# A change to a kernel

A Trainium2 kernel in raw Bass. Each change is traced through the code before it is run; then its result is given, and at the end why.

## The inputs

From the reference program:

~~~python
kernel_name = 'mk_lm_tower_d1_tok_ids2048_r4_551424'
~~~

The reference program's inputs, by name, type and shape:

~~~text
x: int32 [4, 512]
L0_tok_W: float32 [32000, 512]
L0_tok_delta_values: float32 [32768]
L0_tok_token_indices: int32 [64]
L0_attn_norm_w: float32 [512]
L0_attn_in_proj_w: float32 [6448, 512]
L0_attn_conv_w: float32 [3072, 4]
L0_attn_conv_b: float32 [3072]
L0_attn_dt_bias: float32 [48]
L0_attn_A_log: float32 [48]
L0_attn_D_param: float32 [48]
L0_attn_inner_norm_w: float32 [3072]
L0_attn_out_proj_w: float32 [512, 3072]
L0_attn_conv_state: float32 [1, 3072, 3]
L0_attn_ssm_state: float32 [1, 48, 128, 64]
L0_ffn_w1: float32 [2048, 512]
L0_ffn_g1: float32 [512]
L0_ffn_w2: float32 [2048, 512]
L0_ffn_g2: float32 [512]
L0_ffn_w3: float32 [512, 2048]
L0_ffn_g3: float32 [2048]
~~~

## The kernel

This version passes the check below. Parts that the changes do not touch are left out, as marked.

~~~python
from contextlib import ExitStack
import numpy as np
import concourse.bass as bass
from concourse import mybir
F32 = mybir.dt.float32
F32R = mybir.dt.float32r
BF16 = mybir.dt.bfloat16
I32 = mybir.dt.int32
ALU = mybir.AluOpType
ACT = mybir.ActivationFunctionType
AX = mybir.AxisListType
P = 128
VOCAB, DIM, TRAINED = 32000, 512, 64
BATCH, SEQ = 4, 512
TOKENS = BATCH * SEQ
TILES = TOKENS // P
KT = DIM // P
HEADS, HEAD, STATE, TAPS = 48, 64, 128, 4
INNER = HEADS * HEAD
GH = 4
GC = GH * HEAD
GROUPS = HEADS // GH
GT = GC // P
CHUNKS = SEQ // P
SLOTS = BATCH * CHUNKS
# ... lines 26 to 31 left out
def newton_rsqrt(eng, sem, count, y, v, t, steps=3):
# ... lines 33 to 44 left out
def embed(nc, d, k):
    with ExitStack() as ctx:
        def sb(name, shape, dt=F32):
            return ctx.enter_context(nc.sbuf_tensor(name, shape, dt))
        def sem(name):
            return ctx.enter_context(nc.semaphore(name))
        id_row = k["b_tok"][0:TRAINED, :, :].rearrange("p t c -> p (t c)").bitcast(I32)
        row_f = k["c_t"][0:TRAINED, :]
        row_wrap = k["cb"][0:TRAINED, :, :].rearrange("p t c -> p (t c)")
# ... lines 54 to 58 left out
        tok = sb("tok", [TRAINED, 1], I32)
        tok_f = sb("tok_f", [TRAINED, 1])
        tok_wrap = sb("tok_wrap", [TRAINED, 1])
        delta = sb("delta", [TRAINED, DIM])
        delta_rest = sb("delta_rest", [TRAINED, DIM])
        delta_parts = sb("delta_parts", [TRAINED, 3, DIM], BF16)
        norm_row = sb("norm_row", [P, DIM])
        stats = sb("stats", [P, TILES, 6])
        mv = sb("mv", [P, TILES, 2])
        names = ("var", "rstd", "ms", "rrms", "tmp_c", "shift")
        var, rstd, ms, rrms, tmp, shift = (sb(n, [P, TILES]) for n in names)
        x1 = sb("x1", [P, 4, DIM])
        resid = sb("resid", [P, 2, DIM])
# ... lines 72 to 78 stand in the diff
        bcd_loaded, bcd_hi_done, stats_ready = sem("em_bcd"), sem("em_bcdhi"), sem("em_stats")
        added, x1_ready, resid_ready, xs_ready = sem("em_added"), sem("em_x1"), sem("em_resid"), sem("em_xs")
        resid_stored = [sem(f"em_stored{i}") for i in range(2)]
        xt_done, hi_done, lo_done = sem("em_xt"), sem("em_hi"), sem("em_lo")
        w_loaded = [sem(f"em_w{i}") for i in range(2)]
        w_summed = sem("em_wsum")
        h0 = k["acc"]
        n_w = 3 * HIDDEN * DIM // P // WCOLS
        QT = TILES // 4
        block = ctx.enter_context(nc.Block())
        @block.sync
        def _(sp):
            sp.dma_start(id_col[:, :], d["id_col"]).then_inc(loaded, 16)
            sp.dma_start(tok[:, :], d["tok"]).then_inc(loaded, 16)
            sp.dma_start(id_row, d["id_row"].partition_broadcast(TRAINED)).then_inc(loaded, 16)
            sp.dma_start(delta[:, :], d["delta"]).then_inc(loaded, 16)
            sp.dma_start(norm_row[:, :], d["norm_w"].partition_broadcast(P)).then_inc(loaded, 16)
            sp.dma_start(k["ident"][:, :], d["ident"]).then_inc(loaded, 16)
# ... lines 97 to 124 left out
        def _(act):
            act.wait_ge(bcd_loaded, 16)
            act.activation(k["bcd_hi"][:, :, :], k["bcd_raw"][:, :, :], ACT.Identity).then_inc(bcd_hi_done, 1)
            def sizes(n):
                act.wait_ge(w_loaded[n % 2], 16 * (n // 2 + 1))
                act.activation(w_raw[:, n % 2, :], w_raw[:, n % 2, :], ACT.Abs,
                               accum_out=k["w_sum"][:, n:n + 1]).then_inc(w_summed, 1)
            def normalised(t):
                if t >= 4:
                    act.wait_ge(xs_ready, t - 3)
                    act.wait_ge(resid_ready, t - 3)
                act.activation(x1[:, t % 4, :], h0[:, t, :], ACT.Identity, scale=rstd[:, t:t + 1],
                               bias=shift[:, t:t + 1]).then_inc(x1_ready, 1)
# ... lines 138 to 151 stand in the diff
        def _(pe):
            pe.wait_ge(hit_ready, 1)
            for t in range(TILES):
                if t >= 4:
                    pe.wait_ge(added, t - 3)
                for i in range(3):
                    last = pe.matmul(p_delta[t % 4][:, :], hit[:, t * P:(t + 1) * P], delta_parts[:, i, :],
                                     start=(i == 0), stop=(i == 2))
# ... lines 160 to 169 stand in the diff
        def _(dve):
            n = 0
            def link(ins):
                nonlocal n
                n += 1
                ins.then_inc(chain, 1)
                dve.wait_ge(chain, n)
            def wrapped(f, wrap, ints):
                link(dve.tensor_copy(f, ints))
                link(dve.tensor_scalar(wrap, f, 0.0, float(VOCAB), ALU.is_lt, ALU.mult))
                link(dve.tensor_tensor(f, f, wrap, ALU.add))
            dve.wait_ge(loaded, 6 * 16)
            wrapped(col_f[:, :], col_wrap[:, :], id_col[:, :])
# ... lines 183 to 201 left out
                    dve.bn_stats(stats[:, t - 1, :], h0[:, t - 1, :]).then_inc(chain, 1)
                    n += 1
            dve.wait_ge(added, TILES)
            link(dve.bn_stats(stats[:, TILES - 1, :], h0[:, TILES - 1, :]))
            for t in range(TILES):
                dve.bn_aggr(mv[:, t, :], stats[:, t, :]).then_inc(chain, 1)
            n += TILES
            dve.wait_ge(chain, n)
            link(dve.tensor_scalar(var[:, :], mv[:, :, 1], EPS_NORM, None, ALU.add))
            n = newton_rsqrt(dve, chain, n, rstd[:, :], var[:, :], tmp[:, :])
            link(dve.tensor_tensor(ms[:, :], rstd[:, :], rstd[:, :], ALU.mult))
            link(dve.tensor_tensor(ms[:, :], ms[:, :], mv[:, :, 1], ALU.mult))
            link(dve.tensor_scalar(ms[:, :], ms[:, :], EPS_RMS, None, ALU.add))
# ... lines 215 to 231 stand in the diff
        def sb(name, shape, dt=F32):
            return ctx.enter_context(nc.sbuf_tensor(name, shape, dt))
        def sem(name):
            return ctx.enter_context(nc.semaphore(name))
        TC = TILES * HEADS
        w_hi, w_lo = k["bcd_hi"], k["bcd_lo"]
        b_t = sb("b_t", [P, TOKENS])
        dt_pre = sb("dt_pre", [HEADS, TOKENS])
        soft = sb("soft", [HEADS, TOKENS])
        cum = sb("cum", [HEADS, TOKENS])
        cum_hi = sb("cum_hi", [HEADS, TOKENS], F32R)
        cum_lo = sb("cum_lo", [HEADS, TOKENS], F32R)
        cum_tok = sb("cum_tok", [P, TC])
        tri = sb("tri", [P, P])
        pick_last = sb("pick_last", [P, P])
# ... lines 247 to 253 stand in the diff
        cols_f = soft[0:10, 2 * GH * P:2 * GH * P + 2 * P].rearrange("r (n c) -> r n c", n=2)
        p_proj = [ctx.enter_context(nc.psum_tensor(f"p_bcd{i}", [P, SEQ], F32)) for i in range(2)]
        p_cb = ctx.enter_context(nc.psum_tensor("p_cb", [P, 4, P], F32))
        p_bt = ctx.enter_context(nc.psum_tensor("p_bt", [P, 4, P], F32))
        p_ct = [ctx.enter_context(nc.psum_tensor(f"p_ct{i}", [P, 512], F32)) for i in range(2)]
        p_cq = [ctx.enter_context(nc.psum_tensor(f"p_cq{i}", [P, 512], F32)) for i in range(2)]
        HC = TC // 2
        loaded, biases = sem("bd_loaded"), sem("bd_biases")
        proj_done, evicted_a, evicted_v = sem("bd_proj"), sem("bd_eva"), sem("bd_evv")
        steps_a, steps_v, consts = sem("bd_sa"), sem("bd_sv"), sem("bd_consts")
        cb_done, cb_masked, bt_done, bt_copied = sem("bd_cb"), sem("bd_cbm"), sem("bd_bt"), sem("bd_btc")
        cum_ready, hi_ready, lo_ready, stored = sem("bd_cum"), sem("bd_hi"), sem("bd_lo"), sem("bd_stored")
        ct_done, tok_ready, cq_done, diff_ready = sem("bd_ct"), sem("bd_tok"), sem("bd_cq"), sem("bd_diff")
        keep_in, zeroed = sem("bd_keep"), sem("bd_zero")
        sizes, mean_done, ln_in, ln_done = sem("bd_sizes"), sem("bd_mean"), sem("bd_lnin"), sem("bd_ln")
        block = ctx.enter_context(nc.Block())
        @block.sync
        def _(sp):
# ... lines 272 to 278 stand in the diff
                sp.dma_start(to, of).then_inc(loaded, 16)
            sp.wait_ge(steps_v, 1)
            sp.dma_start(dt_pre[:, :], d["keep"].partition_broadcast(HEADS)).then_inc(keep_in, 16)
            sp.wait_ge(hi_ready, 1)
            sp.dma_start(d["cum"][0], cum_hi[:, :].bitcast(F32)).then_inc(stored, 16)
            sp.wait_ge(lo_ready, 1)
            sp.dma_start(d["cum"][1], cum_lo[:, :].bitcast(F32)).then_inc(stored, 16)
            sp.wait_ge(stored, 32)
        @block.gpsimd
        def _(pool):
            pool.memset(k["acc"][:, :, :], 0.0).then_inc(zeroed, 1)
        @block.tensor
        def _(pe):
            def project(n, b, j):
# ... lines 293 to 295 left out
                for w, x in ((w_hi, k["x_hi"]), (w_hi, k["x_lo"]), (w_lo, k["x_hi"])):
                    for c in range(KT):
                        last = pe.matmul(p_proj[n % 2][:, :], w[:, c, j * P:(j + 1) * P],
                                         x[:, c, b * SEQ:(b + 1) * SEQ], start=(i == 0), stop=(i == 3 * KT - 1))
                        i += 1
                last.then_inc(proj_done, 1)
# ... lines 302 to 308 left out
            for b in range(BATCH):
                for j in range(2):
                    project(BATCH + 2 * b + j, b, j)
                if b == 1:
                    pe.wait_ge(cum_ready, 1)
                    for t in range(TILES):
                        h, c = t // (TILES // 2), t % (TILES // 2)
                        last = pe.transpose(p_ct[h][:, c * HEADS:(c + 1) * HEADS], cum[:, t * P:(t + 1) * P],
                                            k["ident"][0:HEADS, 0:HEADS])
                    last.then_inc(ct_done, 1)
# ... lines 319 to 323 left out
                for q in range(CHUNKS):
                    at = slice((b * CHUNKS + q) * P, (b * CHUNKS + q + 1) * P)
                    last = pe.matmul(p_cb[:, q, :], b_t[:, at], k["c_t"][:, at], start=True, stop=True)
                last.then_inc(cb_done, 1)
                for q in range(CHUNKS):
                    at = slice((b * CHUNKS + q) * P, (b * CHUNKS + q + 1) * P)
                    last = pe.transpose(p_bt[:, q, :], b_t[:, at], k["ident"][:, :])
                last.then_inc(bt_done, 1)
            pe.wait_ge(tok_ready, 2)
            pe.wait_ge(ln_in, 1)
            for h in range(2):
                last = pe.matmul(p_cq[h][:, 0:HC], pick_last[:, :], cum_tok[:, h * HC:(h + 1) * HC],
                                 start=True, stop=True)
            last.then_inc(cq_done, 1)
        @block.scalar
        def _(act):
            act.wait_ge(biases, 2 * 16)
            act.activation(neg_a[:, :], a_log[:, :], ACT.Exp).then_inc(steps_a, 1)
            for b in range(BATCH):
                at = slice(b * SEQ, (b + 1) * SEQ)
                act.wait_ge(proj_done, b + 1)
# ... lines 345 to 351 stand in the diff
            act.wait_ge(steps_a, 3)
            act.activation(soft[:, :], soft[:, :], ACT.Ln, bias=1.0).then_inc(steps_a, 1)
            act.wait_ge(ln_in, 1)
            act.activation(k["ath"][:, :], den[:, :], ACT.Ln).then_inc(ln_done, 1)
            for b in range(BATCH):
                act.wait_ge(proj_done, BATCH + 2 * b + 1)
                act.activation(b_t[:, b * SEQ:(b + 1) * SEQ], p_proj[0][:, :], ACT.Identity).then_inc(evicted_a, 1)
                if b == 1:
                    act.wait_ge(cum_ready, 1)
                    act.activation(cum_hi[:, :], cum[:, :], ACT.Identity).then_inc(hi_ready, 1)
                act.wait_ge(bt_done, b + 1)
                act.activation(k["b_tok"][:, b * CHUNKS:(b + 1) * CHUNKS, :], p_bt[:, :, :], ACT.Identity
                               ).then_inc(bt_copied, 1)
                if b == 1:
                    act.wait_ge(tok_ready, 2)
                    act.activation(k["e_cum"][:, :], cum_tok[:, :], ACT.Exp)
            act.wait_ge(cq_done, 1)
            for h in range(2):
                act.activation(k["e_all"][:, h * HC:(h + 1) * HC], p_cq[h][:, 0:HC], ACT.Exp).then_inc(steps_a, 1)
            act.wait_ge(diff_ready, 2)
# ... lines 372 to 380 stand in the diff
                              ).then_inc(sizes, 1)
            dve.wait_ge(mean_done, 1)
            dve.tensor_scalar(s3[:, :], p_cq[0][:, 0:3], 1.0 / (HIDDEN * DIM), None, ALU.mult).then_inc(sizes, 1)
            dve.wait_ge(sizes, 2)
            dve.tensor_scalar(k["inv3"][:, :], s3[:, :], EPS_BIT, None, ALU.add).then_inc(sizes, 1)
            dve.tensor_scalar(den[:, :], s3[:, :], -1.0, 1.0, ALU.mult, ALU.add).then_inc(sizes, 1)
            dve.wait_ge(sizes, 4)
            dve.reciprocal(k["inv3"][:, :], k["inv3"][:, :])
            dve.reciprocal(den[:, :], den[:, :]).then_inc(sizes, 1)
            dve.wait_ge(sizes, 5)
            dve.scalar_tensor_tensor(out=den[:, :], in0=s3[:, :], scalar=1.0, in1=den[:, :],
                                     op0=ALU.add, op1=ALU.mult).then_inc(ln_in, 1)
            dve.wait_ge(ln_done, 1)
# ... lines 394 to 400 left out
            def mask_cb(b):
                dve.wait_ge(cb_done, b + 1)
                dve.tensor_tensor(k["cb"][:, b * CHUNKS:(b + 1) * CHUNKS, :], p_cb[:, :, :],
                                  tri[:, :].unsqueeze(1).to_broadcast([P, CHUNKS, P]), ALU.mult
# ... lines 405 to 429 left out
def mixer(nc, d, k):
    with ExitStack() as ctx:
        def sb(name, shape, dt=F32):
            return ctx.enter_context(nc.sbuf_tensor(name, shape, dt))
        def sem(name):
            return ctx.enter_context(nc.semaphore("mx_" + name))
        stage = sb("stage", [P, 2, DIM])
        wi_hi = sb("wi_hi", [P, 2 * GT, KT, P], F32R)
        wi_lo = sb("wi_lo", [P, 2 * GT, KT, P], F32R)
# ... lines 439 to 441 left out
        d_now = sb("d_now", [P, GH])
        all_now = sb("all_now", [P, TILES, GH])
# ... lines 444 to 448 left out
        m_t = sb("m_t", [P, 2, GH, P])
        x_dec = sb("x_dec", [P, GH, HEAD])
        xd = sb("xd", [P, GH, HEAD])
        y = sb("y", [P, 2, GC])
        h_first = sb("h_first", [P, GH, HEAD])
        h_next = sb("h_next", [P, GH, HEAD])
        h_dec = sb("h_dec", [P, GH, HEAD])
# ... lines 456 to 459 left out
        def bank(name, shape):
            return ctx.enter_context(nc.psum_tensor(name, shape, F32))
        p_proj = [bank(f"p_proj{i}", [P, SEQ]) for i in range(2)]
        p_d = bank("p_d", [P, GH, P])
        p_y = bank("p_y", [P, 2, GH, HEAD])
        p_s = bank("p_s", [P, 512])
        p_yt = bank("p_yt", [P, 512])
        p_xt = bank("p_xt", [P, CHUNKS, P])
        p_o = bank("p_o", [P, DIM])
        raw_in = [sem(f"raw_in{i}") for i in range(2)]
        rows_in = [sem(f"rows_in{i}") for i in range(2)]
        h_in = sem("h_in")
        w_hi_done, w_lo_done = sem("w_hi"), sem("w_lo")
        par_done = sem("par")
        tables_done = sem("tables")
        proj_done = sem("proj")
        raw_done, tap_done = sem("raw"), sem("tap")
        conv_done = sem("conv")
# ... lines 478 to 484 stand in the diff
        sq_done, o_done, acc_done = sem("sq"), sem("o"), sem("acc")
        def wait(eng, s, per_group, g, local, unit=1):
            v = count(per_group, g, local)
            if isinstance(v, int) and v <= 0:
                return
            eng.wait_ge(s, v * unit)
        def exists(g, slot):
            return not isinstance(g, int) or 0 <= g * SLOTS + slot < GROUPS * SLOTS
        def groups(eng, body):
            for s in range(-4, SLOTS):
                body(0, s)
            with eng.Fori(1, GROUPS - 1) as g:
                for s in range(SLOTS):
                    body(g, s)
            for s in range(SLOTS + 2):
# ... lines 500 to 506 left out
        block = ctx.enter_context(nc.Block())
        @block.sync
        def _(sp):
# ... lines 510 to 512 left out
            def load_rows(g, s):
                wait(sp, d_done, 16, g, s - 1)
                at = slice((s % SLOTS) * P, (s % SLOTS + 1) * P)
                gg = g + s // SLOTS
                heads = bass.ds(gg * GH, GH)
                sp.dma_start(k["rows"][0:2, s % 2, :].bitcast(F32).rearrange("r (h t) -> r h t", h=GH),
                             d["cum"][:, heads, at]).then_inc(rows_in[s % 2], 16)
                for part in range(2):
                    sp.dma_start(k["cols"][2 + part * GH:2 + (part + 1) * GH, s % 2, :].bitcast(F32),
                                 d["cum"][part, heads, at]).then_inc(rows_in[s % 2], 16)
            def body(g, s):
# ... lines 524 to 534 left out
                if s in (4, 5, 8, 9) and exists(g, SLOTS):
                    j = (4, 5, 8, 9).index(s)
                    load_weights(g, j + 2, d["w_in"][g + 1, j])
                if s == 14 and exists(g, SLOTS):
# ... lines 539 to 543 left out
        def _(pe):
            def split_products(out, w_hi, w_lo, x_hi, x_lo, order=(0, 1, 2)):
                n = len(w_hi)
                for p, k_th in enumerate(order):
                    w, x = ((w_hi, x_hi), (w_hi, x_lo), (w_lo, x_hi))[k_th]
                    for c in range(n):
                        last = pe.matmul(out, w[c], x[c], start=(p == 0 and c == 0),
                                         stop=(p == 2 and c == n - 1))
                return last
            def body(g, s):
                if exists(g, s + 4):
                    i, j, is_x = kind(s)
                    b = i % BATCH
                    if i % BATCH == 0:
                        wait(pe, w_lo_done, 6, g, (6 if i else 0) + j + 1)
                    if is_x:
                        wait(pe, z_done, 8, g, x_count(i - 1, j))
                    else:
                        wait(pe, raw_done, 8, g, x_count(i, j - GT))
                        wait(pe, tap_done, 8, g, x_count(i, j - GT))
                    at = slice(b * SEQ, (b + 1) * SEQ)
                    split_products(p_proj[j % 2][:, :],
                                   [wi_hi[:, j, c, :] for c in range(KT)], [wi_lo[:, j, c, :] for c in range(KT)],
# ... lines 567 to 580 stand in the diff
                    if s == 2:
                        wait(pe, w_lo_done, 6, g, 6)
                    o = s % 2
                    split_products(p_o[:, :], [g_hi[:, o, c, :] for c in range(GT)],
                                   [g_lo[:, o, c, :] for c in range(GT)],
                                   [wo_hi[:, c, :] for c in range(GT)], [wo_lo[:, c, :] for c in range(GT)]
                                   ).then_inc(o_done, 1)
                i, q = s // CHUNKS, s % CHUNKS
                if exists(g, s):
                    wait(pe, y_done, 16, g, s)
                    if q == 0:
                        state = h_first
                        if i == 0:
# ... lines 594 to 598 left out
                    at = slice((s % SLOTS) * P, (s % SLOTS + 1) * P)
                    pe.matmul(p_y[:, 1, :, :], k["c_t"][:, at], state[:, :, :], start=True, stop=True)
                    wait(pe, m_done, 16, g, s + 1)
                    for h in range(GH):
                        last = pe.matmul(p_y[:, 0, h, :], m_t[:, s % 2, h, :],
                                         x_tok[:, i % 2, q, h * HEAD:(h + 1) * HEAD], start=True, stop=True)
                    last.then_inc(y_mm, 1)
                if q >= 2 and exists(g, s + 4):
# ... lines 607 to 609 left out
                    for c in range(CHUNKS):
                        last = pe.transpose(p_xt[:, c, :], conv[:, j, c * P:(c + 1) * P], k["ident"][:, :])
                    last.then_inc(xt_done, 1)
                if q < CHUNKS - 1 and exists(g, s):
                    wait(pe, xdec_done, 12, g, state_count(i, q))
                    wait(pe, h_done, 12, g, state_count(i, q) - 1)
                    pe.matmul(p_s[:, 0:GC], k["b_tok"][:, s % SLOTS, :],
                              x_dec[:, :, :].rearrange("p h c -> p (h c)"), start=True, stop=True
                              ).then_inc(s_done, 1)
                if exists(g, s - 1):
                    wait(pe, y_done, 16, g, s)
                    wait(pe, gate_done, 16, g, s - 1)
                    for c in range(GT):
                        last = pe.transpose(p_yt[:, c * P:(c + 1) * P], y[:, (s - 1) % 2, c * P:(c + 1) * P],
                                            k["ident"][:, :])
                    last.then_inc(yt_done, 1)
            groups(pe, body)
        @block.scalar
        def _(act):
            def weight_hi(g, n):
                wait(act, raw_in[n % 2], 3, g, (4 + n) // 2 + 1, 16)
                if n < 2:
                    wait(act, o_done, 16, g, 0)
                    wait(act, par_done, 2, g, 2)
                    act.activation(wo_hi[:, n, :], stage[:, n % 2, :], ACT.Identity,
                                   scale=half[:, 6 * n + 5:6 * n + 6]).then_inc(w_hi_done, 1)
                else:
                    wait(act, proj_done, 16, g, 12 + n - 2 + 1)
                    act.activation(wi_hi[:, n - 2, :, :].rearrange("p c m -> p (c m)"), stage[:, n % 2, :],
                                   ACT.Identity).then_inc(w_hi_done, 1)
            def body(g, s):
# ... lines 641 to 643 left out
                if exists(g, s - 2):
                    wait(act, gate_done, 16, g, s - 1)
                    wait(act, o_done, 16, g, s - 3)
                    act.activation(g_hi[:, s % 2, :, :], gate[:, :, :], ACT.Identity).then_inc(ghi_done, 1)
                if exists(g, s - 1):
# ... lines 649 to 651 left out
                    at = ((s - 1) % SLOTS) * GROUPS + gg
# ... lines 653 to 655 left out
                if exists(g, s + 4):
                    wait(act, proj_done, 16, g, 4 * i + j + 1)
                    if is_x:
                        wait(act, conv_done, 24, g, 3 * x_count(i - 1, j))
                        act.activation(pad[:, j, TAPS - 1:], p_proj[j % 2][:, :], ACT.Identity).then_inc(raw_done, 1)
                        wait(act, par_done, 2, g, 2 * (i // BATCH) + 2)
                        wait(act, xt_done, 8, g, x_count(i - 1, j))
                        act.activation(conv[:, j, :], p_proj[j % 2][:, :], ACT.Identity,
                                       bias=half[:, 6 * j + 4:6 * j + 5], scale=half[:, 6 * j + 3:6 * j + 4]
                                       ).then_inc(tap_done, 1)
                    else:
                        wait(act, gate_done, 16, g, 4 * (i - 1))
                        act.activation(z2[:, i % 2, j - GT, :], p_proj[j % 2][:, :], ACT.Tanh, scale=0.5
                                       ).then_inc(zth_done, 1)
# ... lines 670 to 676 stand in the diff
                    act.activation(th_x[:, :], conv[:, j - 1, :], ACT.Tanh).then_inc(xth_done, 1)
                if s == 1:
                    for n in range(2):
                        weight_hi(g, n)
                i, q = s // CHUNKS, s % CHUNKS
                if q >= 2 and exists(g, s + 4):
                    j = q - 2
                    wait(act, xt_done, 8, g, x_count(i + 1, j))
                    wait(act, y_mm, 16, g, 4 * i)
                    wait(act, xd_done, 16, g, 4 * i)
                    wait(act, xdec_done, 12, g, 3 * i)
                    act.activation(x_tok[:, (i + 1) % 2, :, j * P:(j + 1) * P], p_xt[:, :, :], ACT.Identity
                                   ).then_inc(xtok_done, 1)
                if 8 <= s < 12 and exists(g, SLOTS):
# ... lines 691 to 693 left out
        def _(dve):
# ... lines 695 to 709 left out
            def tables(g):
                dve.tensor_copy(d_now[:, :], k["d_row"][:, bass.ds(g * GH, GH)]).then_inc(tables_done, 1)
                dve.tensor_copy(all_now[:, :, :], k["e_all"][:, :].rearrange("p (t h) -> p t h", h=HEADS)
                                [:, :, bass.ds(g * GH, GH)]).then_inc(tables_done, 1)
            def per_head(e, t, g):
                return e[:, bass.ds(g * GH + t * HEADS, GH)].unsqueeze(2).to_broadcast([P, GH, HEAD])
            def body(g, s):
# ... lines 717 to 732 left out
                if q < CHUNKS - 1 and exists(g, s):
                    wait(dve, xtok_done, 8, g, x_count(i, GT - 1))
                    wait(dve, s_done, 12, g, state_count(i, q) - 1)
                    dve.tensor_tensor(x_dec[:, :, :],
                                      x_tok[:, i % 2, q, :].rearrange("p (h c) -> p h c", h=GH),
                                      per_head(k["e_rest"], s % SLOTS, g), ALU.mult).then_inc(xdec_done, 1)
# ... lines 739 to 748 left out
                if s > -4 and exists(g, s + 3):
                    if is_x:
                        n = x_count(i, j)
                        wait(dve, raw_done, 8, g, n)
                        wait(dve, par_done, 2, g, 2 * (i // BATCH) + 2)
                        wait(dve, tap_done, 8, g, n)
                        for tap in range(TAPS - 1):
                            wait(dve, conv_done, 24, g, 3 * (n - 1) + tap)
                            dve.scalar_tensor_tensor(out=conv[:, j, :], in0=pad[:, j, tap:tap + SEQ],
                                                     scalar=half[:, 6 * j + tap:6 * j + tap + 1], in1=conv[:, j, :],
                                                     op0=ALU.mult, op1=ALU.add).then_inc(conv_done, 1)
                    else:
                        n = x_count(i, j - GT)
                        wait(dve, zth_done, 8, g, n)
                        dve.scalar_tensor_tensor(out=z2[:, i % 2, j - GT, :], in0=z2[:, i % 2, j - GT, :], scalar=1.0,
                                                 in1=p_proj[j % 2][:, :], op0=ALU.add, op1=ALU.mult
                                                 ).then_inc(z_done, 1)
                if exists(g, s + 1):
                    wait(dve, e_done, 16, g, s + 2)
                    dve.tensor_tensor(m_t[:, (s + 1) % 2, :, :], m_t[:, (s + 1) % 2, :, :],
                                      k["cb"][:, (s + 1) % SLOTS, :].unsqueeze(1).to_broadcast([P, GH, P]), ALU.mult
                                      ).then_inc(m_done, 1)
                i, q = s // CHUNKS, s % CHUNKS
                yv = y[:, s % 2, :].rearrange("p (h c) -> p h c", h=GH)
                if exists(g, s):
                    t = s % SLOTS
                    wait(dve, y_mm, 16, g, s + 1)
                    wait(dve, yt_done, 16, g, s - 1)
                    wait(dve, sq_done, 16, g, s - 1)
                    dve.tensor_tensor(yv, p_y[:, 1, :, :], per_head(k["e_cum"], t, g), ALU.mult
                                      ).then_inc(ys_done, 1)
                    if q < CHUNKS - 1:
                        wait(dve, s_done, 12, g, state_count(i, q))
                        wait(dve, hdec_done, 12, g, state_count(i, q))
                        dve.tensor_tensor(h_next[:, :, :], h_dec[:, :, :],
                                          p_s[:, 0:GC].rearrange("p (h c) -> p h c", h=GH), ALU.add
                                          ).then_inc(h_done, 1)
                if exists(g, s - 2):
                    wait(dve, o_done, 16, g, s - 1)
                    t = (s - 2) % SLOTS
# ... lines 789 to 793 left out
                if 8 <= s < 12 and exists(g, SLOTS):
                    weight_lo(g, s - 6)
                if s == 15 and exists(g, SLOTS):
                    tables(g + 1)
                if s == 10 and exists(g, SLOTS):
# ... lines 799 to 803 left out
        def _(pool):
            def per_head(e):
                return e.unsqueeze(2).to_broadcast([P, GH, HEAD])
            def body(g, s):
                if not exists(g, s) or s < 0:
                    return
                i, q, t = s // CHUNKS, s % CHUNKS, s % SLOTS
# ... lines 811 to 814 left out
                pool.tensor_tensor(xd[:, :, :], x_tok[:, i % 2, q, :].rearrange("p (h c) -> p h c", h=GH),
# ... lines 816 to 828 left out
                yv = y[:, s % 2, :].rearrange("p (h c) -> p h c", h=GH)
                pool.tensor_tensor(yv, yv, xd[:, :, :], ALU.add).then_inc(yx_done, 1)
            groups(pool, body)
def ffn(nc, d, k):
    with ExitStack() as ctx:
        def sb(name, shape, dt=F32):
            return ctx.enter_context(nc.sbuf_tensor(name, shape, dt))
        def sem(name):
            return ctx.enter_context(nc.semaphore("ff_" + name))
# ... lines 838 to 842 left out
        tern = sb("tern", [P, 3, KT * HIDDEN], BF16)
# ... lines 844 to 856 left out
        q_t = sb("q_t", [P, 2, 2 * KT, P], BF16)
# ... lines 858 to 867 left out
        def bank(name, shape, dt=F32):
            return ctx.enter_context(nc.psum_tensor(name, shape, dt))
        p1 = [bank(f"p_w1_{i}", [P, DIM]) for i in range(2)]
        p2 = [bank(f"p_w2_{i}", [P, DIM]) for i in range(2)]
        p_q = bank("p_q", [P, 2 * KT, P], BF16)
        p_h = [bank(f"p_h{i}", [P, HH, P], BF16) for i in range(2)]
        p_o = bank("p_out", [P, DIM])
        loaded, first = sem("loaded"), sem("first")
# ... lines 876 to 887 left out
        def wait(eng, s, per_tile, t, local=0, unit=1):
            g, k_th = t
            value = (2 * per_tile * unit) * g + (per_tile * k_th + local) * unit
            if isinstance(value, int) and value <= 0:
                return
            eng.wait_ge(s, value)
# ... lines 894 to 907 left out
        block = ctx.enter_context(nc.Block())
        @block.sync
        def _(sp):
# ... lines 911 to 914 left out
            for n in range(2):
                sp.dma_start(g12[:, n, :], d["g12"][n].partition_broadcast(P)).then_inc(loaded, 16)
            sp.dma_start(g3[:, :], d["g3"].partition_broadcast(P)).then_inc(loaded, 16)
# ... lines 918 to 937 left out
        def _(pe):
            def turn_inputs(t):
                wait(pe, q12_done, 2, t, 2)
                wait(pe, qtc_done, 1, t)
                for w in range(2):
                    for c in range(KT):
                        last = pe.transpose(p_q[:, w * KT + c, :], q12[:, w, c * P:(c + 1) * P], k["ident_b"][:, :])
                last.then_inc(qt_done, 1)
            def turn_hidden(t, half):
                wait(pe, q3_done, 1, t, 1)
                wait(pe, htc_done, 2, t, half - 1)
                for c in range(HH):
                    at = (half * HH + c) * P
                    last = pe.transpose(p_h[half][:, c, :], q3[:, at:at + P], k["ident_b"][:, :])
                last.then_inc(ht_done, 1)
            def up(t, n):
                wait(pe, qtc_done, 1, t, 1)
                wait(pe, h_done, NQ, t, n - 1)
                for w, p in ((0, p1), (1, p2)):
                    for c in range(KT):
                        at = c * HIDDEN + n * DIM
                        last = pe.matmul(p[n % 2][:, :], q_t[:, t[1] % 2, w * KT + c, :], tern[:, w, at:at + DIM],
                                         start=(c == 0), stop=(c == KT - 1))
                last.then_inc(w12_done, 1)
            def down(t):
                wait(pe, res_done, 1, t)
                for c in range(HT):
                    if c % HH == 0:
                        wait(pe, htc_done, 2, t, 1 + c // HH)
                    last = pe.matmul(p_o[:, :], q3_t[:, c, :], tern[:, 2, c * DIM:(c + 1) * DIM],
                                     start=(c == 0), stop=(c == HT - 1))
                last.then_inc(o_done, 1)
# ... lines 970 to 986 left out
        def _(act):
            def squashed(i):
                act.wait_ge(raw_in[i % 2], 16 * (i // 2 + 1))
                act.activation(raw[:, i % 2, :], raw[:, i % 2, :], ACT.Tanh,
                               scale=k["inv3"][:, i // per_w:i // per_w + 1]).then_inc(tanh_done, 1)
# ... lines 992 to 1010 left out
            def body(t):
                back = tile(t, -2)
                for n in range(NQ):
                    if exists(t):
# ... lines 1015 to 1017 left out
                        act.activation(sw[:, n % 2, :], p1[n % 2][:, :], ACT.Silu,
                                       scale=deq12[:, t[1] % 2, 0:1]).then_inc(sw_done, 1)
# ... lines 1020 to 1040 left out
        def _(pool):
            pool.wait_ge(loaded, 3 * 16)
# ... lines 1043 to 1053 left out
        def _(dve):
# ... lines 1055 to 1093 left out
            dve.wait_ge(loaded, 3 * 16)
# ... lines 1095 to 1221 left out
def build(nc, d):
    d = dict(d)
    d["resid"] = nc.dram_tensor("resid_scratch", [TILES, P, DIM], F32, kind="Internal").ap()
    d["cum"] = nc.dram_tensor("cum_scratch", [2, HEADS, TOKENS], F32, kind="Internal").ap()
    with ExitStack() as ctx:
        def sb(name, shape, dt=F32):
            return ctx.enter_context(nc.sbuf_tensor(name, shape, dt))
        TC = TILES * HEADS
        k = {
# ... lines 1231 to 1236 left out
            "ident_b": sb("ident_b", [P, P], BF16),
        }
        with ExitStack() as inner:
            def sbi(name, shape, dt=F32):
                return inner.enter_context(nc.sbuf_tensor(name, shape, dt))
            k.update({
                "x_hi": sbi("x_hi", [P, KT, TOKENS], F32R),
                "x_lo": sbi("x_lo", [P, KT, TOKENS], F32R),
                "b_tok": sbi("b_tok", [P, TILES, P]),
                "c_t": sbi("c_t", [P, TOKENS]),
                "cb": sbi("cb", [P, TILES, P]),
                "e_cum": sbi("e_cum", [P, TC]),
                "e_all": sbi("e_all", [P, TC]),
# ... lines 1250 to 1256 stand in the diff
            with ExitStack() as early:
                for name, dt in (("bcd_raw", F32), ("bcd_hi", F32R), ("bcd_lo", F32R)):
                    k[name] = early.enter_context(nc.sbuf_tensor(name, [P, KT, 3 * P], dt))
                embed(nc, d, k)
                decays(nc, d, k)
            mixer(nc, d, k)
        ffn(nc, d, k)
def layouts(x, L0_tok_W, L0_tok_delta_values, L0_tok_token_indices, L0_attn_norm_w, L0_attn_in_proj_w,
            L0_attn_conv_w, L0_attn_conv_b, L0_attn_dt_bias, L0_attn_A_log, L0_attn_D_param,
            L0_attn_inner_norm_w, L0_attn_out_proj_w, L0_attn_conv_state, L0_attn_ssm_state,
            L0_ffn_w1, L0_ffn_g1, L0_ffn_w2, L0_ffn_g2, L0_ffn_w3, L0_ffn_g3):
    c = np.ascontiguousarray
    w = np.asarray(L0_attn_in_proj_w)
    turned = c(w.T).reshape(KT, P, w.shape[0]).transpose(1, 0, 2)
    z, xc = turned[:, :, :INNER], turned[:, :, INNER:2 * INNER]
    w_in = np.stack([xc.reshape(P, KT, GROUPS, GT, P), z.reshape(P, KT, GROUPS, GT, P)], 3)
    w_in = w_in.transpose(2, 3, 4, 0, 1, 5).reshape(GROUPS, 2 * GT, P, KT * P)
    at = 2 * INNER
    w_bcd = np.concatenate([turned[:, :, at:at + 2 * STATE], turned[:, :, at + 2 * STATE:],
                            turned[:, :, :P - HEADS]], 2)
    per_channel = np.concatenate([np.asarray(L0_attn_conv_w), np.asarray(L0_attn_conv_b)[:, None],
                                  np.asarray(L0_attn_inner_norm_w)[:, None]], 1)
    params = np.concatenate([per_channel.reshape(GROUPS, GT, P, 6).transpose(2, 0, 1, 3).reshape(P, GROUPS, 12),
                             np.asarray(L0_attn_conv_state)[0].reshape(GROUPS, GT, P, 3).transpose(2, 0, 1, 3)
                             .reshape(P, GROUPS, 6)], 2)
    kmajor = lambda a, n: c(np.asarray(a).T).reshape(n, P, -1).transpose(1, 0, 2).reshape(P, -1, WCOLS).transpose(1, 0, 2)
    first = np.asarray(L0_attn_ssm_state)[0].reshape(GROUPS, GH, STATE, HEAD).transpose(0, 2, 1, 3)
    i = np.arange(P)
    rows = np.zeros((10, 2, GH, P), np.float32)
    cols = np.zeros((10, 2, P), np.float32)
    cols[0:2] = 1.0
    for part in range(2):
        for h in range(GH):
            rows[2 + part * GH + h, :, h, :] = -1.0
    return {
        "id_col": c(np.asarray(x).reshape(TILES, P).T),
        "id_row": c(np.asarray(x).reshape(TOKENS)),
        "tok": c(np.asarray(L0_tok_token_indices).reshape(TRAINED, 1)),
        "delta": c(np.asarray(L0_tok_delta_values).reshape(DIM, TRAINED).T),
        "W": c(np.asarray(L0_tok_W)),
        "norm_w": c(np.asarray(L0_attn_norm_w)),
        "w_in": c(w_in), "w_bcd": c(w_bcd), "params": c(params),
        "w_out": c(np.asarray(L0_attn_out_proj_w).T).reshape(GROUPS, GT, P, DIM),
        "dt_bias": c(np.asarray(L0_attn_dt_bias).reshape(HEADS, 1)),
        "a_log": c(np.asarray(L0_attn_A_log).reshape(HEADS, 1)),
        "D": c(np.asarray(L0_attn_D_param)),
        "h_first": c(first),
        "w_ffn": c(np.concatenate([kmajor(L0_ffn_w1, KT), kmajor(L0_ffn_w2, KT), kmajor(L0_ffn_w3, HT)], 0)),
        "g12": c(np.stack([np.asarray(L0_ffn_g1), np.asarray(L0_ffn_g2)])),
        "g3": c(np.asarray(L0_ffn_g3)),
# ... lines 1307 to 1313 stand in the diff
    }
def kernel(**inputs):
    import concourse.bacc as bacc
    from concourse.bass_utils import run_bass_kernel_spmd
    nc = bacc.Bacc("TRN2", target_bir_lowering=False, num_devices=1)
    arrays, d = {}, {}
    for name, a in layouts(**inputs).items():
        a = np.ascontiguousarray(a)
        arrays[f"in_{name}"] = a
        d[name] = nc.dram_tensor(f"in_{name}", a.shape, mybir.dt.from_np(a.dtype), kind="ExternalInput").ap()
    d["out"] = nc.dram_tensor("out_dram", [TOKENS, DIM], F32, kind="ExternalOutput").ap()
    build(nc, d)
    result = run_bass_kernel_spmd(nc, [arrays], core_ids=[0])
    return result.results[0]["out_dram"].reshape(BATCH, SEQ, DIM)
~~~

## The check

Each version is built for the chip and then run in the instruction-level simulator with its race detector on. The run must end, and the outputs must be finite and agree with the reference within bounds. A version can fail by a data race, a semaphore race, a deadlock, NaN or inf, wrong values, a read of memory that it has not written, or a refusal by the build. The simulator fills memory that was never written with NaN and refuses most reads of bytes that still belong to an earlier tile.

## Change 1, to the kernel above

~~~diff
--- before.py
+++ after.py
@@ -72,7 +72,7 @@
         xs = sb("xs", [P, 2, DIM])
         w_raw = sb("w_raw", [P, 2, WCOLS])
         p_delta = [ctx.enter_context(nc.psum_tensor(f"p_delta{i}", [P, DIM], F32)) for i in range(4)]
-        p_xt = [ctx.enter_context(nc.psum_tensor(f"p_xt{i}", [P, KT, P], F32)) for i in range(2)]
+        p_xt = [ctx.enter_context(nc.psum_tensor(f"p_xt{i}", [P, KT, P], F32)) for i in range(4)]
         loaded, ids_ready, chain = sem("em_loaded"), sem("em_ids"), sem("em_chain")
         hit_ready, delta_done = sem("em_hit"), sem("em_delta")
         gathered = [sem(f"em_gathered{i}") for i in range(4)]
@@ -138,14 +138,14 @@
             for n in range(n_w - 4):
                 sizes(n)
             act.wait_ge(stats_ready, 1)
-            normalised(0)
-            normalised(1)
+            for t in range(3):
+                normalised(t)
             for t in range(TILES):
                 act.wait_ge(xt_done, t + 1)
-                act.activation(k["x_hi"][:, :, t * P:(t + 1) * P], p_xt[t % 2][:, :, :], ACT.Identity
+                act.activation(k["x_hi"][:, :, t * P:(t + 1) * P], p_xt[t % 4][:, :, :], ACT.Identity
                                ).then_inc(hi_done, 1)
-                if t + 2 < TILES:
-                    normalised(t + 2)
+                if t + 3 < TILES:
+                    normalised(t + 3)
                 if t % 4 == 1:
                     sizes(n_w - 4 + t // 4)
         @block.tensor
@@ -160,10 +160,10 @@
                 last.then_inc(delta_done, 1)
             for t in range(TILES):
                 pe.wait_ge(xs_ready, t + 1)
-                if t >= 2:
-                    pe.wait_ge(lo_done, t - 1)
+                if t >= 4:
+                    pe.wait_ge(lo_done, t - 3)
                 for j in range(KT):
-                    last = pe.transpose(p_xt[t % 2][:, j, :], xs[:, t % 2, j * P:(j + 1) * P],
+                    last = pe.transpose(p_xt[t % 4][:, j, :], xs[:, t % 2, j * P:(j + 1) * P],
                                         k["ident"][:, :])
                 last.then_inc(xt_done, 1)
         @block.vector
@@ -215,17 +215,17 @@
             dve.scalar_tensor_tensor(out=shift[:, :], in0=mv[:, :, 0], scalar=-1.0, in1=rstd[:, :],
                                      op0=ALU.mult, op1=ALU.mult).then_inc(stats_ready, 1)
             n = newton_rsqrt(dve, chain, n, rrms[:, :], ms[:, :], tmp[:, :])
-            for t in range(TILES + 1):
+            for t in range(TILES + 2):
                 if t < TILES:
                     dve.wait_ge(x1_ready, t + 1)
                     if t >= 2:
                         dve.wait_ge(xt_done, t - 1)
                     dve.scalar_tensor_tensor(out=xs[:, t % 2, :], in0=x1[:, t % 4, :], scalar=rrms[:, t:t + 1],
                                              in1=norm_row[:, :], op0=ALU.mult, op1=ALU.mult).then_inc(xs_ready, 1)
-                if t >= 1:
-                    u = t - 1
+                if t >= 2:
+                    u = t - 2
                     dve.wait_ge(hi_done, u + 1)
-                    dve.tensor_tensor(k["x_lo"][:, :, u * P:(u + 1) * P], p_xt[u % 2][:, :, :],
+                    dve.tensor_tensor(k["x_lo"][:, :, u * P:(u + 1) * P], p_xt[u % 4][:, :, :],
                                       k["x_hi"][:, :, u * P:(u + 1) * P], ALU.subtract).then_inc(lo_done, 1)
 def decays(nc, d, k):
     with ExitStack() as ctx:
@@ -247,7 +247,6 @@
         dt_bias = sb("dt_bias", [HEADS, 1])
         a_log = sb("a_log", [HEADS, 1])
         neg_a = sb("neg_a", [HEADS, 1])
-        neg_mask_f = sb("neg_mask_f", [P, P])
         ones = k["c_t"][:, 0:P]
         sum3, s3, den = (sb(n, [P, 3]) for n in ("sum3", "s3", "den"))
         rows_f = soft[0:10, 0:2 * GH * P].rearrange("r (n c) -> r n c", n=2)
@@ -272,7 +271,7 @@
             for to, of in ((dt_bias[:, :], d["dt_bias"]), (a_log[:, :], d["a_log"])):
                 sp.dma_start(to, of).then_inc(biases, 16)
             for to, of in ((ones, d["ones"]), (tri[:, :], d["tri"]),
-                           (pick_last[:, :], d["pick_last"]), (neg_mask_f[:, :], d["neg_mask"]),
+                           (pick_last[:, :], d["pick_last"]),
                            (rows_f, d["rows"]), (cols_f, d["cols"]),
                            (k["d_row"][:, :], d["D"].partition_broadcast(P)),
                            (k["params"][:, :, :], d["params"])):
@@ -345,7 +344,7 @@
                 act.activation(dt_pre[:, at], p_proj[b % 2][0:HEADS, :], ACT.Identity,
                                bias=dt_bias[:, 0:1]).then_inc(evicted_a, 1)
             act.wait_ge(evicted_a, BATCH)
-            act.wait_ge(consts, 4)
+            act.wait_ge(consts, 3)
             act.activation(soft[:, :], dt_pre[:, :], ACT.Abs).then_inc(steps_a, 1)
             act.wait_ge(steps_a, 2)
             act.activation(soft[:, :], soft[:, :], ACT.Exp, scale=-1.0).then_inc(steps_a, 1)
@@ -372,9 +371,8 @@
             act.activation(k["e_rest"][:, :], k["e_rest"][:, :], ACT.Exp)
         @block.vector
         def _(dve):
-            dve.wait_ge(loaded, 8 * 16)
+            dve.wait_ge(loaded, 7 * 16)
             dve.tensor_copy(k["ident_b"][:, :], k["ident"][:, :]).then_inc(consts, 1)
-            dve.tensor_copy(k["neg_mask"][:, :], neg_mask_f[:, :]).then_inc(consts, 1)
             dve.tensor_copy(k["rows"][:, :, :], rows_f).then_inc(consts, 1)
             dve.tensor_copy(k["cols"][:, :, :], cols_f).then_inc(consts, 1)
             dve.tensor_reduce(sum3[:, :], k["w_sum"][:, :].rearrange("p (w c) -> p w c", w=3), AX.X, ALU.add
@@ -478,7 +476,7 @@
         xth_done, zth_done = sem("xth"), sem("zth")
         x_done, z_done = sem("x"), sem("z")
         xt_done, xtok_done = sem("xt"), sem("xtok")
-        d_done, e_done, m_done = sem("d"), sem("e"), sem("m")
+        d_done, relu_done, e_done, m_done = sem("d"), sem("relu"), sem("e"), sem("m")
         y_mm, ys_done, xd_done, yx_done, y_done = sem("y_mm"), sem("ys"), sem("xd"), sem("yx"), sem("y")
         xdec_done, s_done, hdec_done, h_done = sem("xdec"), sem("s"), sem("hdec"), sem("h")
         yt_done, gate_done, ghi_done, glo_done = sem("yt"), sem("gate"), sem("ghi"), sem("glo")
@@ -567,14 +565,11 @@
                                    [k["x_hi"][:, c, at] for c in range(KT)], [k["x_lo"][:, c, at] for c in range(KT)]
                                    ).then_inc(proj_done, 1)
                 if exists(g, s + 1):
-                    wait(pe, e_done, 16, g, s + 1)
+                    wait(pe, relu_done, 16, g, s + 1)
                     wait(pe, rows_in[(s + 1) % 2], 24, g, 3 * ((s + 1) // 2 + 1), 16)
                     pe.matmul(p_d[:, :, :], k["cols"][:, (s + 1) % 2, :],
                               k["rows"][:, (s + 1) % 2, :].rearrange("r (h t) -> r h t", h=GH),
-                              start=True, stop=False)
-                    pe.matmul(p_d[:, :, :], k["ident_b"][:, :],
-                              k["neg_mask"][:, :].unsqueeze(1).to_broadcast([P, GH, P]),
-                              start=False, stop=True).then_inc(d_done, 1)
+                              start=True, stop=True).then_inc(d_done, 1)
                 if exists(g, s - 2):
                     wait(pe, glo_done, 16, g, s - 1)
                     wait(pe, acc_done, 16, g, s - 2)
@@ -670,7 +665,10 @@
                 if exists(g, s + 1):
                     wait(act, d_done, 16, g, s + 2)
                     wait(act, y_mm, 16, g, s)
-                    act.activation(m_t[:, (s + 1) % 2, :, :], p_d[:, :, :], ACT.Exp).then_inc(e_done, 1)
+                    act.activation(m_t[:, (s + 1) % 2, :, :], p_d[:, :, :], ACT.Relu, scale=-1.0).then_inc(relu_done, 1)
+                    wait(act, relu_done, 16, g, s + 2)
+                    act.activation(m_t[:, (s + 1) % 2, :, :], m_t[:, (s + 1) % 2, :, :], ACT.Exp, scale=-1.0
+                                   ).then_inc(e_done, 1)
                 if j in (1, 2) and exists(g, s + 3):
                     wait(act, conv_done, 24, g, 3 * x_count(i, j - 1))
                     wait(act, x_done, 8, g, x_count(i, j - 1) - 1)
@@ -1250,7 +1248,6 @@
                 "e_rest": sbi("e_rest", [P, TC]),
                 "d_row": sbi("d_row", [P, HEADS]),
                 "params": sbi("params", [P, GROUPS, 18]),
-                "neg_mask": sbi("neg_mask", [P, P], BF16),
                 "rows": sbi("rows", [10, 2, GH * P], F32R),
                 "cols": sbi("cols", [10, 2, P], F32R),
             })
@@ -1307,7 +1304,6 @@
         "ident": np.eye(P, dtype=np.float32),
         "ones": np.ones((P, P), np.float32),
         "tri": (i[:, None] <= i[None, :]).astype(np.float32),
-        "neg_mask": np.where(i[:, None] <= i[None, :], 0.0, -1e38).astype(np.float32),
         "pick_last": np.broadcast_to((i == P - 1)[:, None], (P, P)).astype(np.float32),
         "keep": (np.arange(TOKENS) % P != 0).astype(np.float32),
         "rows": rows.reshape(10, 2, GH * P), "cols": cols,
~~~

### Trace

1. Hunks in order.
- embed: `p_xt` grows from 2 to 4 PSUM tensors.
- embed, ScalarE: three tiles are normalised ahead instead of two; `x_hi` reads `p_xt[t % 4]`.
- embed, TensorE: the wait becomes `lo_done >= t - 3` from t = 4, and the target is `p_xt[t % 4]`.
- embed, VectorE: `x_lo` lags by two tiles, over TILES + 2 trips.
- decays: `neg_mask_f`, its DMA and its copy go; `loaded` falls from 8 to 7 and `consts` from 4 to 3.
- mixer: new semaphore `relu_done`; the mask matmul goes; TensorE waits on `relu_done`; ScalarE does Relu, then Exp in place in `m_t`.
- build and layouts: `neg_mask` goes.

2. Does PSUM still hold embed? `p_delta` is four tensors of 512 fp32, 2 KiB or one bank each. `p_xt` is now four tensors [P, 4, 128], also 2 KiB each. That makes 8 banks, exactly the number the Trainium skill's PSUM page gives. decays uses 2+1+1+2+2 = 8 and mixer 2+6 = 8, so no outer PSUM tensor is held. It fits.

3. Can TensorE overwrite a `p_xt` bank still being read? At t = 4 it writes bank slot 0 after `lo_done >= 1`, so lo(0) is done, and lo(0) itself waited for `hi_done >= 1`. Both readers of tile 0 are finished. At t = 9, `lo_done >= 6` covers lo(5), and 9 % 4 = 5 % 4 = 1. At t = 15, `lo_done >= 12` covers lo(11), slot 3. For t < 4 each slot is fresh. Readers of one tile, ScalarE then VectorE, are ordered by `hi_done`, so no bank has two engines at once.

4. Does the new lag close a wait cycle? VectorE t = 0, 1, 2 needs `x1_ready` 1, 2, 3, supplied by `normalised(0..2)`. At t = 2 it also needs `xt_done >= 1`, which needs only `xs_ready >= 1`. It then does lo(0) after hi(0). At t = 3 it needs `x1_ready >= 4`: `normalised(3)` follows hi(0), which needs `xt_done >= 1`. A middle trip, t = 8: `normalised(8)` follows hi(5), which needs transpose 5, which needs `xs_ready >= 6` and `lo_done >= 2`; lo(1) was VectorE trip 3. Then lo(6) needs hi(6), whose transpose needs `xs_ready >= 7` and `lo_done >= 3`, already reached. Last trips: t = 16 does lo(14), t = 17 does lo(15), and `t < TILES` guards the xs part. Every tile gets its lo and nothing waits on later work.

5. Are `x1` and `xs` reused safely? `normalised(4)` runs after hi(1) and waits `xs_ready >= 1` and `resid_ready >= 1`, so slot 0's two consumers are done. `normalised(15)` waits for 12 of each, covering tile 11 in slot 3. `xs[t % 2]` is rewritten after `xt_done >= t - 1`, covering tile t - 2. The producer of `resid_ready` is left out; the value demanded per tile is unchanged. The `sizes` calls keep the same order and arguments.

6. Do decays' counts match? The DMA list now holds ones, tri, pick_last, rows, cols, d_row, params: seven, giving 112 = 7*16. `consts` gets ident_b, rows, cols: three. ScalarE overwrites `soft`, where `rows_f` and `cols_f` live, only after `consts >= 3`, so both staging copies have finished. Any `loaded` or `consts` wait in the unprinted lines is unseen.

7. What does the product mean without the mask? Row and column layout: cols 0:2 are ones against cum hi/lo in rows 0:2; cols 2:10 hold cum hi/lo against -1 in the matching head. So `p_d[s', h, t']` = cum(t') - cum(s'), with all ten rows present. One matmul with start and stop both true overwrites the bank, and its width is 4*128 = 512 columns.

8. Could the unmasked upper part give inf? `e_cum` is Exp of `cum_tok` with no negative scale, so cum likely falls along a chunk. For s' > t' `p_d` is positive and a direct Exp could overflow. Relu with scale -1 makes it 0, and Exp(-0) = 1. For s' <= t' it gives -p_d, and Exp with scale -1 restores exp(p_d). Rounding noise above zero becomes 1. All values lie in [0, 1].

9. Who zeroes the future entries now? `m_t` is multiplied by `k["cb"]`. `mask_cb` writes cb as `p_cb` times `tri`; `p_cb` has B tokens on partitions and C tokens along the free axis, the same orientation as `p_d`, and `tri` is 1 where partition <= column. The product 1 * 0 is 0. The old mask duplicated this zeroing except for its overflow protection.

10. Is the Relu to Exp dependency on ScalarE enforced? Relu increments `relu_done`; ScalarE then waits `16g + s + 2`. For s = -1 that is 1, just after the first Relu; for s = 7 it is 9; for s = 15 it is 17, matching the next group's slot 0. Exactly one Relu occurs per `d_done` increment. At the final group s = 15 fails `exists`, so no extra wait appears. The in-place read therefore has its completion semaphore.

11. Is TensorE's earlier release of `p_d` safe? Before writing slot s + 1 it waits `relu_done >= 16g + s + 1`, meaning Relu of slot s has completed. Exp reads only `m_t`, so nothing else reads `p_d`. For s = -1, g = 0 the value is 0 and `wait` skips it: no earlier slot of mixer has used `p_d`. Rows and cols are reloaded behind `d_done`, now on the only matmul.

12. Does losing TensorE's `e_done` wait drop other orderings? Relu sits at the old Exp's place, so earlier ScalarE work remains covered; only the new Exp is not. TensorE touches `m_t` only after `m_done`, and VectorE's multiply waited on `e_done`. Relu's own write of `m_t[(s + 1) % 2]` waits `y_mm >= s`, so slot s - 1's matmuls have read that half.

13. New operands: Relu reads PSUM and writes fp32 SBUF, legal on ScalarE; the activation page says relu is filler in every table set, and exp shares a set with tanh. `ident_b` is still written for ffn.

14. No fault remains. The riskiest new access is the in-place Exp on `m_t`, closed by `wait(act, relu_done, 16, g, s + 2)`; the four-bank rotation is closed by `lo_done >= t - 3`. The remaining doubt is unprinted waits and the sign of cum. The forecast is that the check is met.

Verdict before the run: it passes the check (chance of passing: 91 in 100).

### Result

The version passed the check.

## Why change 1 passed

A near version produced NaN or inf:

~~~text
NonfiniteError: dt.float32@p_d_set:[[512, 128], [1, 512]]_acted has 2610 nonfinite elements, 3.9825439453125%
~~~

From that version to this one:

~~~diff
--- before.py
+++ after.py
@@ -477,5 +477,5 @@
         x_done, z_done = sem("x"), sem("z")
         xt_done, xtok_done = sem("xt"), sem("xtok")
-        d_done, e_done, m_done = sem("d"), sem("e"), sem("m")
+        d_done, relu_done, e_done, m_done = sem("d"), sem("relu"), sem("e"), sem("m")
         y_mm, ys_done, xd_done, yx_done, y_done = sem("y_mm"), sem("ys"), sem("xd"), sem("yx"), sem("y")
         xdec_done, s_done, hdec_done, h_done = sem("xdec"), sem("s"), sem("hdec"), sem("h")
@@ -566,5 +566,5 @@
                                    ).then_inc(proj_done, 1)
                 if exists(g, s + 1):
-                    wait(pe, e_done, 16, g, s + 1)
+                    wait(pe, relu_done, 16, g, s + 1)
                     wait(pe, rows_in[(s + 1) % 2], 24, g, 3 * ((s + 1) // 2 + 1), 16)
                     pe.matmul(p_d[:, :, :], k["cols"][:, (s + 1) % 2, :],
@@ -666,5 +666,8 @@
                     wait(act, d_done, 16, g, s + 2)
                     wait(act, y_mm, 16, g, s)
-                    act.activation(m_t[:, (s + 1) % 2, :, :], p_d[:, :, :], ACT.Exp).then_inc(e_done, 1)
+                    act.activation(m_t[:, (s + 1) % 2, :, :], p_d[:, :, :], ACT.Relu, scale=-1.0).then_inc(relu_done, 1)
+                    wait(act, relu_done, 16, g, s + 2)
+                    act.activation(m_t[:, (s + 1) % 2, :, :], m_t[:, (s + 1) % 2, :, :], ACT.Exp, scale=-1.0
+                                   ).then_inc(e_done, 1)
                 if j in (1, 2) and exists(g, s + 3):
                     wait(act, conv_done, 24, g, 3 * x_count(i, j - 1))
@@ -761,7 +764,7 @@
                 if exists(g, s + 1):
                     wait(dve, e_done, 16, g, s + 2)
-                    dve.scalar_tensor_tensor(out=m_t[:, (s + 1) % 2, :, :], in0=m_t[:, (s + 1) % 2, :, :], scalar=1.0,
-                                             in1=k["cb"][:, (s + 1) % SLOTS, :].unsqueeze(1).to_broadcast([P, GH, P]),
-                                             op0=ALU.min, op1=ALU.mult).then_inc(m_done, 1)
+                    dve.tensor_tensor(m_t[:, (s + 1) % 2, :, :], m_t[:, (s + 1) % 2, :, :],
+                                      k["cb"][:, (s + 1) % SLOTS, :].unsqueeze(1).to_broadcast([P, GH, P]), ALU.mult
+                                      ).then_inc(m_done, 1)
                 i, q = s // CHUNKS, s % CHUNKS
                 yv = y[:, s % 2, :].rearrange("p (h c) -> p h c", h=GH)
~~~

The change drops the mask matmul, so `p_d` holds cum(t') - cum(s') for every pair. Where t' comes before s', that difference is positive and can be large. The place most likely to break was the exponential of those entries.

The near version ran `act.activation(m_t[:, (s + 1) % 2, :, :], p_d[:, :, :], ACT.Exp)` straight on that bank. Its message names an activation result from `p_d_set` with 2610 nonfinite elements, 3.98 percent of 128 * 512 = 65536. That is fp32 overflow of Exp. Its clamp, `op0=ALU.min` on VectorE, came after the Exp, when the inf had already been produced.

Here `ACT.Relu, scale=-1.0` first turns positive differences into 0 and the rest into their magnitude. `ACT.Exp, scale=-1.0` then gives values from 0 to 1. The later multiply by `k["cb"]`, which `mask_cb` multiplied by `tri`, removes the future entries. The in-place Exp is ordered after the Relu by `wait(act, relu_done, 16, g, s + 2)`, and TensorE may refill `p_d` once `relu_done` shows its only reader finished.

The deciding rule, clamp the exponent before Exp, comes from the code's arithmetic and the message.

On a chip. No chip run of this version is shown, and a pass in the simulator leaves that open.

The trace in hindsight. Step 8 decided it: "a direct Exp could overflow" is what the near version's message shows, and Relu before Exp prevents it. Steps 10 to 12 correctly closed the new ordering between Relu, Exp and the refill of `p_d`. Recounted: 8 PSUM banks in embed, 7 * 16 = 112 on `loaded`, 3 on `consts`, a wait value of 17 at s = 15. Step 5 left the producer of `resid_ready` open, and step 6 left unprinted `loaded` or `consts` waits open; the pass settles both for the simulator. Step 8 took the sign of cum from the Exp of `cum_tok` with no negative scale; the overflow and the pass fit it. Step 9 rests on the printed start of `mask_cb`.

To carry over. When an additive mask before an exponential is replaced by a multiplicative one after it, check that the exponent is bounded before the Exp; a clamp on its result comes too late for the finite check.
